# A change to a kernel

A Trainium2 kernel in raw Bass. Each change is traced through the code before it is run; then its result is given, and at the end why.

## The inputs

From the reference program:

~~~python
kernel_name = 'mk_xattn_seq_d2_seqx_r4_09ae41'
~~~

The reference program's inputs, by name, type and shape:

~~~text
x: float32 [2, 1024, 256]
ctx_1024: float32 [2, 77, 256]
L0_xattn_Wq1: float32 [256, 256]
L0_xattn_Wkv1: float32 [256, 512]
L0_xattn_Wo1: float32 [256, 256]
L0_xattn_bo1: float32 [256]
L0_xattn_Wq2: float32 [256, 256]
L0_xattn_Wkv2: float32 [256, 512]
L0_xattn_Wo2: float32 [256, 256]
L0_xattn_bo2: float32 [256]
L0_xattn_Wff1: float32 [256, 2048]
L0_xattn_bff1: float32 [2048]
L0_xattn_Wff2: float32 [1024, 256]
L0_xattn_bff2: float32 [256]
L0_xattn_ln1_s: float32 [256]
L0_xattn_ln1_b: float32 [256]
L0_xattn_ln2_s: float32 [256]
L0_xattn_ln2_b: float32 [256]
L0_xattn_ln3_s: float32 [256]
L0_xattn_ln3_b: float32 [256]
L1_xattn_Wq: float32 [256, 256]
L1_xattn_bq: float32 [256]
L1_xattn_Wk: float32 [256, 256]
L1_xattn_bk: float32 [256]
L1_xattn_Wv: float32 [256, 256]
L1_xattn_bv: float32 [256]
L1_xattn_Wfc: float32 [256, 256]
L1_xattn_bfc: float32 [256]
L1_xattn_norm_w: float32 [256]
~~~

## The kernel

This version passes the check below. Parts that the changes do not touch are left out, as marked.

~~~python
from contextlib import ExitStack
import numpy as np
import concourse.bass as bass
# ... lines 4 to 9 stand in the diff
AX = mybir.AxisListType
P = 128
B, S, D = 2, 1024, 256
T = B * S
NC = D // P
TILES = T // P
BLK = 512
BLOCKS = T // BLK
TPB = BLK // P
H, DH = 16, 16
HG = 4
GROUPS = B * H // HG
GPB = GROUPS // B
KC = S // P
CTX = 77
CTXP = 96
CTXE = CTX + 1
F = 4 * D
FC = F // P
# ... lines 29 to 40 stand in the diff
RMS_EPS = 1e-8
Q_RUNS = ((0, 2), (2, 1))
K_RUNS = ((0, 1), (1, 2))
RUNS = HT * len(Q_RUNS)
HEADS = (0, 2, 1, 3)
# ... lines 46 to 50 left out
def build(nc, a):
    with ExitStack() as ctx:
        ends, sizes = {}, {}
        def sb(name, shape, dt=F32):
            t = ctx.enter_context(nc.sbuf_tensor(name, shape, dt))
            ends[name] = nc.sbuf_base
            sizes[name] = int(np.prod(shape[1:])) * mybir.dt.size(dt)
            return t
        def over(name, old, shape, dt, start=0):
            return nc.alloc_sbuf_tensor_at(name, shape, dt, offset=ends[old] - sizes[old] + start)
        def sem(name):
# ... lines 62 to 70 stand in the diff
        xT = sb("xT", [P, NC, T])
        wkv1, wo1 = sb("wkv1", [P, NC, 2 * D]), sb("wo1", [P, NC, D])
        wq2, wkv2, wo2 = sb("wq2", [P, NC, D]), sb("wkv2", [P, NC, 2 * D]), sb("wo2", [P, NC, D])
        wff1, wff2 = sb("wff1", [P, NC, 2 * F]), sb("wff2", [P, FC, D])
        early = sb("early", [P, 5 * NC * D + 4 * 2 * D])
        wql, wkT, wvT, wfcT, wq1 = (early[:, i * NC * D:(i + 1) * NC * D].rearrange("p (c n) -> p c n", c=NC) for i in range(5))
        vstage = early[:, 5 * NC * D:5 * NC * D + 8 * D].rearrange("p (t h d) -> p t h d", t=4, h=H)
# ... lines 78 to 99 stand in the diff
        wff1_lo = over("wff1_lo", "wff1", [P, NC, 2, FC, P], F32R)
        wff1_v = wff1[:, :, :].rearrange("p c (i f n) -> p c i f n", i=2, f=FC)
        wff2_hi, wff2_lo = over("wff2_hi", "v1", [P, FC, D], F32R), over("wff2_lo", "wff2", [P, FC, D], F32R)
        x_hi = [over(f"x_hi{i}", t, [P, NC, BLK], F32R) for i, t in enumerate(("rest", "outT"))]
        x_lo = over("x_lo", "xT", [P, NC, T], F32R)
        hid = over("hid", "k2", [P, 2, BLK], F32)
        gate = vstage[:, 0:2, :, :].rearrange("p a h d -> p a (h d)")
        st = sb("st", [P, TPB, 6])
# ... lines 108 to 116 stand in the diff
            "p (r t n) -> p r t n", r=BLOCKS, t=TPB)
        p1T = sb("p1T", [P, BLOCKS, BLK])
# ... lines 119 to 124 stand in the diff
        w_in = {n: sem(f"{n}_in") for n in ("cols", "rows", "wqkv1", "wo1", "w2", "wo2", "wff", "wl1", "ctx", "k2")}
        k_in = [sem(f"k_in{i}") for i in range(2)]
        q_in = [[sem(f"q_in{h}{i}") for i in range(2)] for h in range(2)]
        v_in = [sem(f"v_in{i}") for i in range(2)]
        m_in = [sem("m_in0"), sem("m_in1")]
        q2_in = [[sem(f"q2_in{h}{i}") for i in range(4)] for h in range(2)]
        m2_in = [sem(f"m2_in{i}") for i in range(4)]
        part_out = [sem(f"part_out{i}") for i in range(RING)]
# ... lines 133 to 138 stand in the diff
        pj_full, hi_done, rest_done = (sem(n) for n in ("pj_full", "hi_done", "rest_done"))
        v_full, v_done = sem("v_full"), sem("v_done")
        su_full, su_done = sem("su_full"), sem("su_done")
        w1_hi, w1_lo, w2_split, x_hi_done, x_lo_done, hid_hi_done, hid_lo_done = (
            sem(n) for n in ("w1_hi", "w1_lo", "w2_split", "x_hi_done", "x_lo_done", "hid_hi_done", "hid_lo_done"))
        s_full, s_red = sem("s_full"), sem("s_red")
        st_full, exp_done = sem("st_full"), sem("exp_done")
        pv_done, out_copied, out_turned = sem("pv_done"), sem("out_copied"), sem("out_turned")
        m_step, m_turned, m_copied = (sem(n) for n in ("m_step", "m_turned", "m_copied"))
        rec_done, att_done = sem("rec_done"), sem("att_done")
        s2_full, s2_red = sem("s2_full"), sem("s2_red")
        y_full, y_added, bias_added = sem("y_full"), sem("y_added"), sem("bias_added")
# ... lines 151 to 157 stand in the diff
        def num(g):
            return 2 * g[0] + g[1]
        def after(g):
            return (g[0], 1) if g[1] == 0 else (g[0] + 1, 0)
        Q2_SLOT = (0, 2, 1, 3)
        def q2_slot(G, half):
            return qs[:, Q2_SLOT[G % 4], half, :, :]
        def rows_of(tile, n):
            return slice(TILE_ROWS * tile, TILE_ROWS * tile + n)
        def max_rows(tile):
            return slice(TILE_ROWS * tile + MROW, TILE_ROWS * tile + KROWS)
# ... lines 169 to 178 left out
        def proj_bank(u):
            return (4 if u < PROJ_2 else CHAIN) + u % 2
        def part(u):
            return (part_1 if u < PROJ_2 else part_2)[:, u % RING, :, 0:width(u)]
# ... lines 183 to 193 left out
        LINEAR, GATE, WIDE = 4, 5, (0, 1, 6, 7)
# ... lines 195 to 203 left out
        def st_bank(g, k, h):
            tail = isinstance(g[0], int) and g == (LAST_PAIR, 1) and k >= LEAD
            return (ST, ST + 1, 0, 1)[h] if tail else ST + h % 2
        EARLY = 2
        LEAD = 4
        PROJ = [(k, o, blk) for blk in range(2) for k in "qk" for o in range(NC)]
        PROJ_B0 = len(PROJ)
        PROJ += [("k2", o, 0) for o in range(NC)]
        PROJ_K2 = len(PROJ)
        PROJ += [(k, o, blk) for blk in range(2, BLOCKS) for k in "qk" for o in range(NC)]
        PROJ_2 = len(PROJ)
        PROJ += [("q2", o, blk) for blk in range(BLOCKS) for o in range(NC)]
        FIRST_PAIR = 2
# ... lines 217 to 222 stand in the diff
            for _ in range(n):
                next(chain)
        def parts_stored(eng, upto):
            for slot in range(RING):
                eng.wait_ge(part_out[slot], 16 * len(range(slot, upto, RING)))
        @block.sync
        def _(eng):
# ... lines 230 to 235 left out
            eng.dma_start(cols[:, :], a["cols"]).then_inc(w_in["cols"], 16)
            eng.dma_start(wq1[:, :, :], chunks(a["Wq1"])).then_inc(w_in["wqkv1"], 16)
            eng.dma_start(wkv1[:, :, :], chunks(a["Wkv1"])).then_inc(w_in["wqkv1"], 16)
            for blk in range(1, BLOCKS):
                load_x(blk)
            eng.dma_start(ctxT[:, :, :], chunks(a["ctxT"])).then_inc(w_in["ctx"], 16)
            eng.dma_start(wq2[:, :, :], chunks(a["Wq2"])).then_inc(w_in["w2"], 16)
            eng.dma_start(wkv2[:, :, :], chunks(a["Wkv2"])).then_inc(w_in["w2"], 16)
            for t, n in ((wql, "Wq"), (wkT, "WkT"), (wvT, "WvT"), (wfcT, "WfcT")):
                eng.dma_start(t[:, :, :], chunks(a[n])).then_inc(w_in["wl1"], 16)
            eng.dma_start(rows[:, :, :], a["rows"].partition_broadcast(P)).then_inc(w_in["rows"], 16)
            eng.dma_start(wo1[:, :, :], chunks(a["Wo1"])).then_inc(w_in["wo1"], 16)
            def store_parts(u):
                kind, o, blk = PROJ[u]
                eng.wait_ge(rest_done, u + 1)
                slot = u % RING
                if kind == "k2":
                    dst = k2_d[o]
                elif kind == "k":
                    dst = k_d[NC * (blk // 2) + o, :, :, BLK * (blk % 2):BLK * (blk % 2) + BLK]
                else:
                    dst = {"q": q_d, "q2": q2_d}[kind][blk % 2, NC * (blk // 2) + o]
                eng.dma_start(dst.rearrange("i r n -> r i n"), part(u)).then_inc(part_out[slot], 16)
            def store_v(t):
                eng.wait_ge(v_done, t + 2)
                b, kc, pair = t // KC, t % KC, t // 2 % 2
                eng.dma_start(v_d[:, kc:kc + 2, GPB * P * b:GPB * P * b + GPB * P],
                              vstage[:, 2 * pair:2 * pair + 2, :, :].rearrange("p t h d -> p t (h d)")).then_inc(v_out[pair], 16)
            def load_stack(dst, src, gg, runs, done):
                for tile in range(HT):
                    at = HG * gg + HP * tile
# ... lines 267 to 273 stand in the diff
                def of(d):
                    return d[bass.ds(pair, 1)].rearrange("o i p n -> (o i) p n")
                load_stack(stack[:, 2 + slot, :, :], of(k_d), slot, K_RUNS, k_in[slot])
                for h in range(2):
                    load_stack(qs[:, slot, h, :, :], of(q_d[h]), slot, Q_RUNS, q_in[h][slot])
            def load_v(g):
                G, slot = num(g), g[1]
                eng.dma_start(v1[:, slot, :, :], v_d[:, :, bass.ds(P * G, P)]).then_inc(v_in[slot], 16)
            def load_max(g, half):
                G, slot = num(g), g[1]
# ... lines 284 to 290 stand in the diff
                    eng.wait_ge(v_out[s], 16 * tiles // 4)
            for blk in range(BLOCKS):
                if blk == 2:
                    parts_stored(eng, PROJ_B0)
                    eng.wait_ge(pool_step, STACK_SET)
# ... lines 296 to 310 left out
            eng.dma_start(wo2[:, :, :], chunks(a["Wo2"])).then_inc(w_in["wo2"], 16)
            eng.dma_start(wff1[:, :, :], chunks(a["Wff1"])).then_inc(w_in["wff"], 16)
            eng.dma_start(wff2[:, :, :], chunks(a["Wff2"])).then_inc(w_in["wff"], 16)
# ... lines 314 to 329 left out
            def load_q2(G, halves=(0, 1)):
                for h in halves:
                    load_stack(q2_slot(G, h), q2_d[h, G // 2], G % 2, Q_RUNS, q2_in[h][G % 4])
            def load_max_2(G):
# ... lines 334 to 340 stand in the diff
                store_parts(u)
            parts_stored(eng, half)
            load_q2(0)
# ... lines 344 to 348 left out
            for u in range(half, len(PROJ)):
# ... lines 350 to 370 left out
        def _(eng):
            done = [0]
            def alone(ins):
# ... lines 374 to 392 stand in the diff
            alone(eng.memset(p1T[:, :, :], 0.0))
            assert done[0] == CONSTS
            eng.wait_ge(w_in["rows"], 16)
            for n, row in enumerate((ROW_BO1, ROW_BO2, ROW_BFF2)):
                for blk in range(BLOCKS):
                    eng.wait_ge(tok_ready, TPB * (BLOCKS * n + blk + 1))
                    xb = x[:, TPB * blk:TPB * blk + TPB, :]
                    eng.tensor_tensor(xb, xb, rows[:, row:row + 1, :].to_broadcast([P, TPB, D]), ALU.add).then_inc(bias_added, 1)
                if n == 1:
                    eng.wait_ge(w_in["wff"], 32)
                    eng.wait_ge(pv_done, 16 * GROUPS)
                    for f in range(0, FC, 2):
                        hi, w = wff2_hi[:, f:f + 2, :], wff2[:, f:f + 2, :]
                        eng.tensor_copy(hi, w).then_inc(w2_split, 1)
                        eng.wait_ge(w2_split, f + 1)
                        eng.tensor_tensor(wff2_lo[:, f:f + 2, :], w, hi.bitcast(F32), ALU.subtract).then_inc(w2_split, 1)
                        eng.wait_ge(w2_split, f + 2)
                if n == 0:
                    parts_stored(eng, PROJ_K2)
                    for b in range(B):
                        for o in range(NC):
                            for gg in range(2):
# ... lines 415 to 421 stand in the diff
            for blk in range(BLOCKS - 1):
                for i in range(TPB * blk, TPB * blk + TPB):
                    eng.wait_ge(l_scaled, i + 1)
                    eng.tensor_tensor(x[:, i, :], x[:, i, :], rows[:, ROW_W, :], ALU.mult).then_inc(l_out, 1)
        @block.tensor
        def _(eng):
# ... lines 428 to 431 left out
            def turn(phase, blk):
# ... lines 433 to 438 left out
                elif (phase, blk) == (ATT1, BLOCKS - 1):
                    eng.wait_ge(exp_done, 64 * GROUPS)
# ... lines 441 to 451 left out
                for c in range(NC):
                    for t in range(TPB):
# ... lines 454 to 461 left out
                        mm_ = eng.transpose(ps[:, turn_bank(phase, blk, c), P * t:P * t + P], src, ident[:, :])
                    mm_.then_inc(turn_full, 1)
            def turned(phase, blk):
                eng.wait_ge(turn_done, 2 * TURNS.index((phase, blk)) + 2)
            def project(u):
# ... lines 467 to 470 left out
                if u >= 2:
                    eng.wait_ge(rest_done, u - 1)
                for c in range(NC):
                    mm_ = eng.matmul(ps[:, proj_bank(u), 0:n], w[:, c, P * o:P * o + P], src[:, c, c0:c0 + n],
                                     start=(c == 0), stop=(c == NC - 1))
                mm_.then_inc(pj_full, 1)
            def values(t):
                if t >= 2:
                    eng.wait_ge(v_done, t - 1)
                for c in range(NC):
                    mm_ = eng.matmul(ps[:, 6 + t % 2, 0:D], xT[:, c, P * t:P * t + P], wkv1[:, c, D:2 * D],
                                     start=(c == 0), stop=(c == NC - 1))
                mm_.then_inc(v_full, 1)
            def scores(g, j, first=False):
                G, slot = num(g), g[1]
                half, jj = divmod(j, 8)
                q, t = divmod(jj, TPB)
                if j == 0:
                    eng.wait_ge(k_in[slot], 16 * RUNS * (g[0] + 1))
                if j in (0, 8):
                    eng.wait_ge(q_in[half][slot], 16 * RUNS * (g[0] + 1))
                for i in range(2):
# ... lines 493 to 498 stand in the diff
                                         stack[rows_i, 2 + slot, q, BLK * kh:BLK * kh + BLK], start=True, stop=True)
                        if kh == 1:
# ... lines 501 to 517 stand in the diff
                project(u)
            turned(LN1, BLOCKS - 1)
            first_scores = (part for j in range(16 - LEAD) for part in scores((0, 0), j, first=True))
            def tile_of_scores():
# ... lines 522 to 532 left out
            def setup(m, n, terms):
# ... lines 534 to 541 left out
                for i, (lhs, rhs) in enumerate(terms):
                    mm_ = eng.matmul(ps[0:m, 6 + k % 2, 0:n], lhs, rhs, start=(i == 0), stop=(i == len(terms) - 1))
                mm_.then_inc(su_full, 1)
                tile_of_scores()
            eng.wait_ge(w_in["wl1"], 64)
            cut = [slice(CTX * b, CTX * b + CTX) for b in range(B)]
            for b in range(B):
                setup(CTX, D, [(ctxT[:, c, cut[b]], wkv2[:, c, D:2 * D]) for c in range(NC)])
            for w in (wkT, wvT):
                for o in range(NC):
                    setup(P, B * CTX, [(w[:, c, P * o:P * o + P], ctxT[:, c, :]) for c in range(NC)])
# ... lines 553 to 559 stand in the diff
            setup(P, B * CTX, [(bq_wide[:, c, :], kT[:, c, :]) for c in range(NC)])
            eng.wait_ge(w_in["rows"], 16)
            for b in range(B):
                setup(CTX, D, [(vT[:, c, cut[b]], wfcT[:, c, :]) for c in range(NC)]
                      + [(ones[0:1, 0:CTX], rows[0:1, ROW_BFC, :])])
            eng.wait_ge(su_done, SETUP_1 + SETUP_2)
            eng.wait_ge(rest_done, PROJ_2)
            def chain(n, b):
                att, ln, w = ((ATT1, LN2, wo1), (ATT2, LN3, wo2))[n]
                eng.wait_ge(w_in[("wo1", "wo2")[n]], 16)
# ... lines 570 to 575 left out
                for i in range(KC):
# ... lines 577 to 580 left out
                    for c in range(NC):
                        mm_ = eng.matmul(ps[:, out_bank(k), 0:D], attT[i // TPB][:, c, P * t:P * t + P], w[:, c, :],
                                         start=(c == 0), stop=(c == NC - 1))
                    mm_.then_inc(y_full, 1)
# ... lines 585 to 595 left out
            def scores_t(g, k, h, first=False):
                G, slot = num(g), g[1]
# ... lines 598 to 605 left out
                elif h < 2:
                    eng.wait_ge(exp_done, 64 * G + 4 * k + h - 1)
# ... lines 608 to 610 left out
                eng.matmul(ps[:, st_bank(g, k, h), :], stack[rows_of(tile, KROWS), 2 + slot, q, P * kc:P * kc + P],
                           qs[rows_of(tile, KROWS), slot, half, q, :], start=True, stop=True).then_inc(st_full, 1)
            def weigh(g, k):
                G, slot = num(g), g[1]
                half, kc = divmod(k, KC)
                eng.wait_ge(exp_done, 64 * G + 4 * k + 4)
                if k == 0:
                    eng.wait_ge(v_in[slot], 16 * (g[0] + 1))
                if kc == 0 and not (isinstance(G, int) and G == 0 and half == 0):
                    eng.wait_ge(out_copied, 2 * G + half)
                for h in range(HG):
                    mm_ = eng.matmul(ps[32 * h:32 * h + 32, PV, :], v1[:, slot, kc, 32 * h:32 * h + 32],
                                     probs[:, k % 2, h, :], start=(kc == 0), stop=(kc == KC - 1))
                mm_.then_inc(pv_done, 1)
            def turn_out(e, half, m_before):
                eng.wait_ge(out_copied, e + 1)
                eng.wait_ge(m_copied, m_before)
                for t in range(TPB):
                    mm_ = eng.transpose(ps[:, MISC, P * t:P * t + P], outT[:, half, P * t:P * t + P], ident[:, :])
                mm_.then_inc(out_turned, 1)
            def turn_max(g, half):
# ... lines 632 to 638 stand in the diff
                four = scores(lead_g, j) if lead or k < LEAD else iter(())
                for h, n in enumerate((3, 1, 0, 0)):
                    scores_t(g, k, h, first)
                    for _ in range(n):
# ... lines 643 to 645 left out
                    elif h == 2 and not first:
                        weigh(before(g), 15)
                if k == 1 and not first:
# ... lines 649 to 677 left out
            def scores_2(G, m):
                b, slot = G // GPB, Q2_SLOT[G % 4]
# ... lines 680 to 685 left out
                for q in range(HP):
                    for t in (t0, t0 + 1):
                        c = CTXE * (2 * q + t - t0)
                        for tile in range(HT):
                            mm_ = eng.matmul(ps[:, tile, c:c + CTXE], qs[rows_of(tile, ROWS), slot, half, q, P * t:P * t + P],
                                             k2[rows_of(tile, ROWS), b, G % GPB, q, 0:CTXE], start=True, stop=True)
                mm_.then_inc(s2_full, 1)
            def scores_t2(G, n):
                b, (half, h) = G // GPB, divmod(n, HG)
                if n == 0:
# ... lines 696 to 702 stand in the diff
                eng.wait_ge(exp_done, 64 * GROUPS + UNITS * G + 4 * half + 4)
                eng.wait_ge(out_copied, 2 * GROUPS + 2 * G + half)
                for h in range(HG):
                    mm_ = eng.matmul(ps[32 * h:32 * h + 32, PV, :], v2[0:CTXP, b, G % GPB, 32 * h:32 * h + 32],
                                     probs[0:CTXP, half, h, :], start=True, stop=True)
                mm_.then_inc(pv_done, 1)
            def turn_out_2(G, half):
# ... lines 710 to 713 left out
                for t in range(TPB):
                    mm_ = eng.transpose(ps[:, MISC, P * t:P * t + P], outT[:, half, P * t:P * t + P], ident[:, :])
                mm_.then_inc(out_turned, 1)
# ... lines 717 to 723 stand in the diff
                if G + 2 < GROUPS and n % 2 == 0:
                    scores_2(G + 2, n // 2)
                if n == 0 and G >= 1:
# ... lines 727 to 737 left out
            eng.wait_ge(w_in["k2"], 16 * RUNS * B * GPB)
# ... lines 739 to 752 left out
            def widen(n):
# ... lines 754 to 760 left out
                for i, bank, read, full in ((1, GATE, gate_done, ff_gate), (0, LINEAR, hid_done, ff_full)):
                    if n >= 1:
                        eng.wait_ge(read, n)
                    for c in range(NC):
# ... lines 765 to 767 left out
                        mm_ = eng.matmul(ps[:, bank, :], wl, xh[:, c, :], start=False, stop=(c == NC - 1))
                    mm_.then_inc(full, 1)
            def narrow(n):
# ... lines 771 to 775 left out
                for t in range(TPB):
# ... lines 777 to 780 left out
                    mm_ = eng.matmul(out, hl, w2h, start=False, stop=(f == FC - 1))
# ... lines 782 to 785 left out
            def l1_scores(blk):
                turned(X3, blk)
                b = blk // 2
                for t in range(TPB):
                    for c in range(NC):
                        i = TPB * blk + t
                        mm_ = eng.matmul(ps[:, CHAIN, CTX * t:CTX * t + CTX], xT[:, c, P * i:P * i + P],
                                         g1[:, c, CTX * b:CTX * b + CTX], start=(c == 0), stop=(c == NC - 1))
                mm_.then_inc(l_full, 1)
            def l1_turn(blk):
# ... lines 796 to 798 left out
                for t in range(TPB):
                    mm_ = eng.transpose(ps[0:CTX, LINEAR + blk % 2, P * t:P * t + P], s1[:, blk, t, :], ident[:, :])
# ... lines 801 to 842 left out
        def _(eng):
            def turn_copy(phase, blk):
                for c in range(NC):
                    eng.wait_ge(turn_full, 2 * TURNS.index((phase, blk)) + c + 1)
                    src = ps[:, turn_bank(phase, blk, c), :]
                    if phase in (ATT1, ATT2):
                        eng.activation(attT[blk % 2][:, c, :], src, ACT.Copy).then_inc(turn_done, 1)
                    elif phase == X3:
                        eng.activation(xT[:, c, BLK * blk:BLK * blk + BLK], src, ACT.Copy).then_inc(turn_done, 1)
                    else:
                        i = COL_LN + 4 * (LN1, LN2, LN3).index(phase)
                        eng.activation(xT[:, c, BLK * blk:BLK * blk + BLK], src, ACT.Identity,
                                       scale=cols[:, i + c:i + c + 1], bias=cols[:, i + 2 + c:i + 3 + c]).then_inc(turn_done, 1)
            def high(u):
                n, slot = width(u), u % RING
# ... lines 858 to 875 stand in the diff
                for i in range(TPB):
                    u = first_of(blk) + i
                    high(u)
                    values(TPB * blk + i)
                    if blk < 2 and i == 1:
                        turn_copy(LN1, blk + 1)
            def max_copy(e, half):
                eng.wait_ge(m_turned, e + 1)
                eng.activation(mT[0:PARTS * HG * TPB, half, :], ps[0:PARTS * HG * TPB, MISC, 0:P], ACT.Copy).then_inc(m_copied, 1)
            su = [0]
            def setup_done(dst, m, n, bias=None, view=lambda v: v):
# ... lines 887 to 890 left out
                if bias is None:
                    eng.activation(dst, src, ACT.Copy).then_inc(su_done, 1)
                else:
                    eng.activation(dst, src, ACT.Identity, bias=bias).then_inc(su_done, 1)
            eng.wait_ge(pool_step, CONSTS)
# ... lines 896 to 925 left out
            def exps(g, k, pr, first=False):
                G = num(g)
                for h in (2 * pr, 2 * pr + 1):
# ... lines 929 to 935 stand in the diff
                eng.activation(outT[:, half, :], ps[:, PV, :], ACT.Copy).then_inc(out_copied, 1)
            def step(g, k, lead=True, first=False):
                G = num(g)
                if k == 1 and not first:
# ... lines 940 to 942 left out
                exps(g, k, 0, first)
# ... lines 944 to 947 left out
                exps(g, k, 1, first)
# ... lines 949 to 953 left out
                if lead:
                    for k in range(LEAD):
                        step(after(g), k)
# ... lines 957 to 962 stand in the diff
                self_group((gp, 0))
                self_group((gp, 1))
            self_group((LAST_PAIR, 0))
            self_group((LAST_PAIR, 1), lead=False, chain=chain(0, 0))
            out_copy(2 * GROUPS - 1, 1)
            def w1_high(f):
                eng.activation(wff1_hi[:, :, :, f, :], wff1_v[:, :, :, f, :], ACT.Copy).then_inc(w1_hi, 1)
            def x_high(blk):
# ... lines 971 to 974 left out
                eng.wait_ge(turn_done, 2 * TURNS.index((LN3, blk)) + 2)
                eng.activation(x_hi[blk % 2][:, :, :], xT[:, :, BLK * blk:BLK * blk + BLK],
                               ACT.Copy).then_inc(x_hi_done, 1)
            def max_copy_2(G):
                eng.wait_ge(m_turned, 2 * GROUPS + G + 1)
                if G >= 2:
                    eng.wait_ge(m2_in[(G - 2) % 4], 16 * HT * ((G - 2) // 4 + 1))
                eng.activation(mT[0:PARTS * HG * KC, G % 2, :], ps[0:PARTS * HG * KC, MISC, 0:P], ACT.Copy).then_inc(m_copied, 1)
            def exp_2(G, n):
                half, h = divmod(n, HG)
# ... lines 985 to 991 stand in the diff
                eng.wait_ge(out_turned, EARLY + e - 1)
                eng.activation(outT[:, half, :], ps[:, PV, :], ACT.Copy).then_inc(out_copied, 1)
            def cross_unit(G, n):
# ... lines 995 to 1087 left out
        def _(eng):
# ... lines 1089 to 1093 left out
            def link(ins):
                eng.wait_ge(dve_step, begin(ins))
# ... lines 1096 to 1101 left out
            def root_steps(v, y, w, h, scale, e, ready=None):
# ... lines 1103 to 1107 left out
                for i in range(3):
# ... lines 1109 to 1112 left out
                    ins = eng.scalar_tensor_tensor(out=y, in0=w, scalar=1.5, in1=y, op0=ALU.add, op1=ALU.mult)
                    if i == 2 and ready is not None:
                        ins.then_inc(ready, 1)
# ... lines 1116 to 1127 left out
            def norm_steps(n, blk):
# ... lines 1129 to 1131 left out
                for t in range(TPB):
                    i = TPB * blk + t
                    eng.tensor_scalar(tok[:, i, :], x[:, i, :], mv[:, s, t, 0:1], rstd[:, s, t:t + 1],
                                      ALU.subtract, ALU.mult).then_inc(tok_ready, 1)
                    yield
            def norm(n, blk):
                for _ in norm_steps(n, blk):
                    pass
# ... lines 1140 to 1147 stand in the diff
                eng.wait_ge(s_full, 32 * G + 2 * j + i + 1)
                k = HP * TPB * (1 - i) + jj
                eng.tensor_reduce(mm[:, half, k:k + 1], ps[:, 2 * i:2 * i + 2, :], AX.XY, ALU.max).then_inc(s_red, 1)
            def reduce_(g, j):
                for i in range(2):
                    reduce_tile(g, j, i)
# ... lines 1154 to 1174 stand in the diff
                    u = first_of(blk) + i
                    remainder(u)
                    if i < 2:
                        stats(0, blk + 2, 2 * i)
# ... lines 1179 to 1184 stand in the diff
            eng.wait_ge(w_in["cols"], 16)
            for c in range(NC):
                eng.tensor_scalar(bq_wide[:, c, :], ones[:, :], cols[:, COL_BQ + c:COL_BQ + c + 1], None,
                                  ALU.mult).then_inc(c_bq, 1)
# ... lines 1189 to 1204 left out
            def add(n, i):
# ... lines 1206 to 1257 left out
            def attended(g, half):
# ... lines 1259 to 1267 left out
                dst = by_group[:, start:start + n] if isinstance(start, int) else by_group[:, bass.ds(start, n)]
                dst = dst.rearrange("p (t x) -> p t x", t=TPB)[:, :, 64 * g[1]:64 * g[1] + 64].rearrange("p t (h d) -> p t h d", h=HG)
# ... lines 1270 to 1289 left out
            def w1_low(f):
                lo, w, hi = (v[:, :, :, f, :] for v in (wff1_lo, wff1_v, wff1_hi))
                eng.wait_ge(w1_hi, f + 1)
                eng.tensor_tensor(lo, w, hi.bitcast(F32), ALU.subtract).then_inc(w1_lo, 1)
            def x_low(blk):
                cut = slice(BLK * blk, BLK * blk + BLK)
                eng.wait_ge(x_hi_done, blk + 1)
                eng.tensor_tensor(x_lo[:, :, cut], xT[:, :, cut], x_hi[blk % 2][:, :, :].bitcast(F32), ALU.subtract).then_inc(x_lo_done, 1)
            def reduce_2(G, m):
# ... lines 1299 to 1301 left out
                dst = mm[:, G % 2, :].rearrange("p (a f q t) -> p a f q t", a=HT, f=2, q=HP)[:, :, half, :, t0:t0 + 2]
# ... lines 1303 to 1440 left out
~~~

## The check

Each version is built for the chip and then run in the instruction-level simulator with its race detector on. The run must end, and the outputs must be finite and agree with the reference within bounds. A version can fail by a data race, a semaphore race, a deadlock, NaN or inf, wrong values, a read of memory that it has not written, or a refusal by the build. The simulator fills memory that was never written with NaN and refuses most reads of bytes that still belong to an earlier tile.

## Change 1, to the kernel above

~~~diff
--- before.py
+++ after.py
@@ -4,6 +4,7 @@
 from concourse import mybir
 F32 = mybir.dt.float32
 F32R = mybir.dt.float32r
+F16 = mybir.dt.float16
 I32 = mybir.dt.int32
 ACT = mybir.ActivationFunctionType
 ALU = mybir.AluOpType
@@ -29,12 +30,14 @@
 TILE_ROWS, HT = 64, 2
 HP = HG // HT
 PARTS = 2
-RING = 4
+RING = 8
 HID_RING = 4
 FF_LAG = 3
 ROWS = 3 * DH
 MROW = ROWS
 KROWS = ROWS + PARTS
+M_UNIT = 2.0 ** -15
+BOUND_BITS = 202
 SCALE = 64 ** -0.5
 L1_SCALE = 1.0 / 16.0
 LN_EPS = 1e-5
@@ -62,9 +65,9 @@
             return ctx.enter_context(nc.semaphore(name))
         def scratch(name, shape, dt):
             return nc.dram_tensor(name, shape, dt).ap()
-        q_d, q2_d = (scratch(n, [2, B * NC, PARTS, P, BLK], F32) for n in ("q_parts", "q2_parts"))
-        k_d = scratch("k_parts", [B * NC, PARTS, P, S], F32)
-        k2_d = scratch("k2_parts", [NC, PARTS, P, B * CTX], F32)
+        q_d, q2_d = (scratch(n, [2, B * NC, PARTS, P, BLK], F16) for n in ("q_parts", "q2_parts"))
+        k_d = scratch("k_parts", [B * NC, PARTS, P, S], F16)
+        k2_d = scratch("k2_parts", [NC, PARTS, P, B * CTX], F16)
         v_d = scratch("v_groups", [P, KC, GROUPS * P], F32)
         x = sb("x", [P, TILES, D])
         tok = sb("tok", [P, TILES, D])
@@ -78,22 +81,22 @@
         ctxT = sb("ctxT", [P, NC, B * CTX])
         cols = sb("cols", [P, N_COLS])
         rows = sb("rows", [P, 5, D])
-        ident = sb("ident", [P, P])
+        ident, identh = sb("ident", [P, P]), sb("identh", [P, P], F16)
         ones = sb("ones", [P, P])
         bq_wide = sb("bq_wide", [P, NC, P])
-        stack = sb("stack", [P, 4, HP, S], F32R)
+        stack = sb("stack", [P, 8, HP, S], F16)
         qs = stack[:, :, :, :].rearrange("p s h n -> p s (h n)").rearrange("p s (f h n) -> p s f h n", f=2, h=HP)
-        k2 = sb("k2", [P, B, GPB, HP, CTXP], F32R)
+        k2 = sb("k2", [P, B, GPB, HP, P], F16)
         v1 = sb("v1", [P, 2, KC, P])
         attT = (wkv1, wkv2)
         v2 = sb("v2", [P, B, GPB, P])
         rest = sb("rest", [P, 2, BLK])
         probs = sb("probs", [P, 2, HG, BLK])
         def ring(v):
-            return v[:, 0:RING * PARTS * BLK].rearrange("p (s i n) -> p s i n", s=RING, i=PARTS)
+            return v.bitcast(F16)[:, 0:RING * PARTS * BLK].rearrange("p (s i n) -> p s i n", s=RING, i=PARTS)
         part_1, part_2 = ring(probs[:, :, :, :].rearrange("p a b c -> p (a b c)")), ring(early[:, :])
         outT = sb("outT", [P, 2, BLK])
-        half_stack = 2 * HP * S * mybir.dt.size(F32R)
+        half_stack = 4 * HP * S * mybir.dt.size(F16)
         hid_hi = over("hid_hi", "stack", [P, HID_RING, BLK], F32R)
         hid_lo = over("hid_lo", "stack", [P, HID_RING, BLK], F32R, half_stack // 2)
         wff1_hi = over("wff1_hi", "stack", [P, NC, 2, FC, P], F32R, half_stack)
@@ -108,9 +111,17 @@
         mv = sb("mv", [P, 2, TPB, 2])
         var, half_var, rstd = (sb(n, [P, 2, TPB]) for n in ("var", "half_var", "rstd"))
         mm = sb("mm", [P, 2, 32])
-        mpart = sb("mpart", [P, 2, 96])
-        mT = sb("mT", [P, 2, P])
+        mpart = sb("mpart", [P, 2, 96], F16)
+        mT = sb("mT", [P, 2, P], F16)
         rec = sb("rec", [P, 2, TPB * HG])
+        ln_sq, ln_both = sb("ln_sq", [P, 8]), sb("ln_both", [P, 2, NC])
+        wide = rest[:, :, :].rearrange("p a n -> p (a n)")[:, 0:4 * P].rearrange("p (n c x) -> p n c x", n=2, c=NC)
+        ctx_sq = rest[:, 1, 0:NC * B * CTX].rearrange("p (c n) -> p c n", c=NC)
+        w_sq = outT[:, :, :]
+        top = sb("top", [P, 5])
+        fit = sb("fit", [P, 4])
+        fit_i = sb("fit_i", [P, 4], I32)
+        unfit = sb("unfit", [P, 2])
         kT, vT, g1, cb = (sb(n, [P, NC, B * CTX]) for n in ("kT", "vT", "g1", "cb"))
         vw = sb("vw", [P, B, D])
         s1 = probs[:, :, :, :].rearrange("p a b c -> p (a b c)")[:, 0:BLOCKS * TPB * CTX].rearrange(
@@ -119,6 +130,7 @@
         m1, nm1, sum1, r1, ss1, rms, ms, half_ms = (sb(n, [P, BLOCKS, TPB]) for n in ("m1", "nm1", "sum1", "r1", "ss1", "rms", "ms", "half_ms"))
         sq = sb("sq", [P, D])
         ps = ctx.enter_context(nc.psum_tensor("ps", [P, 8, BLK], F32))
+        ps_h = ps[:, 7, :].bitcast(F16)
         ST, PV, MISC = 4, 6, 7
         CHAIN = 2
         x_in = [sem(f"x_in{i}") for i in range(BLOCKS)]
@@ -133,6 +145,7 @@
         v_out = [sem(f"v_out{i}") for i in range(2)]
         y_out = sem("y_out")
         pool_step, c_bq = sem("pool_step"), sem("c_bq")
+        wide_done, w_squared, tops_full, tops_read, fit_done = (sem(n) for n in ("wide_done", "w_squared", "tops_full", "tops_read", "fit_done"))
         dve_step = sem("dve_step")
         var_ready, tok_ready = sem("var_ready"), sem("tok_ready")
         turn_full, turn_done = sem("turn_full"), sem("turn_done")
@@ -151,7 +164,7 @@
         ff_gate, ff_full, narrowed, gate_done, hid_done = sem("ff_gate"), sem("ff_full"), sem("narrowed"), sem("gate_done"), sem("hid_done")
         l_full, l_added, l_max, l_exp, l_turned, l_pT, l_pv, l_y, l_sq, l_root, l_scaled, l_out, l_last = (
             sem(f"l_{n}") for n in ("full", "added", "max", "exp", "turned", "pT", "pv", "y", "sq", "root", "scaled", "out", "last"))
-        IDENTS_SET, V_PADS_SET, STACK_SET, CONSTS = 2, 4, 8, 15
+        IDENTS_SET, V_PADS_SET, STACK_SET, CONSTS = 5, 7, 10, 17
         block = ctx.enter_context(nc.Block())
         LN1, ATT1, LN2, ATT2, LN3, X3 = range(6)
         LAST_PAIR = GROUPS // 2 - 1
@@ -217,6 +230,11 @@
         SETUP_1, SETUP_2 = 6, 5
         def first_of(blk):
             return TPB * blk if blk < 2 else PROJ_K2 + TPB * (blk - 2)
+        def fits_of(u):
+            return 1 if PROJ[u][0] in ("q", "k") else 3
+        def fit_of(u):
+            i = ("q", "k", "q2", "k2").index(PROJ[u][0])
+            return fit[:, i:i + 1]
         def width(u):
             return B * CTX if PROJ[u][0] == "k2" else BLK
         def advance(chain, n):
@@ -267,7 +285,7 @@
                     for i, n in runs:
                         rows = src[0:n].rearrange("i (r h) n -> (i r) h n", r=DH)[:, at:at + HP, :]
                         row = TILE_ROWS * tile + DH * i
-                        eng.dma_start(dst[row:row + DH * n, :, :].bitcast(F32).rearrange("r h n -> r (h n)"),
+                        eng.dma_start(dst[row:row + DH * n, :, :].rearrange("r h n -> r (h n)"),
                                       rows.rearrange("r h n -> r (h n)")).then_inc(done, 16)
             def load_group(g):
                 pair, slot = g
@@ -284,7 +302,7 @@
                 eng.wait_ge(m_copied, 2 * G + half + 1)
                 n = PARTS * HP * TPB
                 for tile in range(HT):
-                    eng.dma_start(qs[max_rows(tile), slot, half, :, :].bitcast(F32).rearrange("i h n -> i (h n)"),
+                    eng.dma_start(qs[max_rows(tile), slot, half, :, :].rearrange("i h n -> i (h n)"),
                                   mT[n * tile:n * tile + n, half, :]).then_inc(m_in[half], 16)
             def v_stored(tiles):
                 for s in range(2):
@@ -334,7 +352,7 @@
                 eng.wait_ge(m_copied, 2 * GROUPS + G + 1)
                 n = PARTS * HP * KC
                 for tile in range(HT):
-                    eng.dma_start(stack[max_rows(tile), Q2_SLOT[G % 4], :, :].bitcast(F32).rearrange("i h n -> i (h n)"),
+                    eng.dma_start(stack[max_rows(tile), Q2_SLOT[G % 4], :, :].rearrange("i h n -> i (h n)"),
                                   mT[n * tile:n * tile + n, G % 2, :]).then_inc(m2_in[G % 4], 16)
             half = PROJ_2 + 2 * NC
             for u in range(PROJ_2, half):
@@ -374,19 +392,20 @@
                 done[0] += 1
                 ins.then_inc(pool_step, 1)
                 eng.wait_ge(pool_step, done[0])
-            alone(eng.memset(ident[:, :], 0.0))
-            alone(eng.affine_select(out=ident[:, :], in_=ident[:, :], compare_op=ALU.not_equal, fill=1.0, base=0,
-                                    pattern=[[-1, P]], channel_multiplier=1))
+            alone(eng.memset(ones[:, :], 1.0))
+            for t in (ident, identh):
+                alone(eng.memset(t[:, :], 0.0))
+                alone(eng.affine_select(out=t[:, :], in_=t[:, :], compare_op=ALU.not_equal, fill=1.0, base=0,
+                                        pattern=[[-1, P]], channel_multiplier=1))
             alone(eng.memset(vstage[:, :, :, :], 0.0))
             alone(eng.memset(vstage[:, :, :, DH:DH + 1], 1.0))
-            alone(eng.memset(ones[:, :], 1.0))
             alone(eng.memset(mpart[:, :, :], 0.0))
             upper = [slice(TILE_ROWS * tile + 32, TILE_ROWS * tile + 64) for tile in range(HT)]
             for half in upper:
-                alone(eng.memset(stack[half, 2:4, :, :].bitcast(F32), 1.0))
-            alone(eng.memset(k2[:, :, :, :, :].bitcast(F32), 0.0))
+                alone(eng.memset(stack[half, 2:4, :, :], 1.0 / M_UNIT))
+            alone(eng.memset(k2[:, :, :, :, :], 0.0))
             for half in upper:
-                alone(eng.memset(k2[half, :, :, :, 0:CTX].bitcast(F32), 1.0))
+                alone(eng.memset(k2[half, :, :, :, 0:CTX], 1.0 / M_UNIT))
             alone(eng.memset(v2[:, :, :, :], 0.0))
             alone(eng.memset(v2[0:CTX, :, :, :].rearrange("p b g (h d) -> p (b g) h d", h=HG)[:, :, :, DH:DH + 1], 1.0))
             alone(eng.memset(vw[:, :, :], 0.0))
@@ -415,7 +434,7 @@
                                 for tile in range(HT):
                                     for i, m in K_RUNS:
                                         row, at = TILE_ROWS * tile + DH * i, HG * gg + HP * tile
-                                        eng.dma_start(k2[row:row + DH * m, b, 2 * o + gg, :, 0:CTX].bitcast(F32),
+                                        eng.dma_start(k2[row:row + DH * m, b, 2 * o + gg, :, 0:CTX],
                                                       k2_d[o, 0:m, :, CTX * b:CTX * b + CTX].rearrange(
                                                           "i (r h) n -> (i r) h n", r=DH)[:, at:at + HP, :]
                                                       ).then_inc(w_in["k2"], 16)
@@ -493,6 +512,8 @@
                     n = 32 * G + 2 * j + i
                     if not (first and n < 2):
                         eng.wait_ge(s_red, n - 1)
+                    if first and n == 0:
+                        eng.wait_ge(tops_read, 2)
                     rows_i = rows_of(1 - i, ROWS)
                     for kh in range(2):
                         mm_ = eng.matmul(ps[:, 2 * i + kh, :], qs[rows_i, slot, half, q, P * t:P * t + P],
@@ -501,17 +522,38 @@
                             mm_.then_inc(s_full, 1)
                         yield
             eng.sem_inc(out_turned, EARLY)
+            def tops(n):
+                eng.wait_ge(wide_done, 2 * NC)
+                eng.wait_ge(w_squared, n + 1)
+                for c in range(NC):
+                    if n == 0:
+                        mm_ = eng.matmul(ps[:, 6, :], wide[:, 0, c, :], w_sq[:, c, :], start=(c == 0), stop=(c == NC - 1))
+                    else:
+                        eng.matmul(ps[:, 0, 0:D], wide[:, 1, c, :], w_sq[:, c, 0:D], start=(c == 0), stop=(c == NC - 1))
+                if n == 0:
+                    mm_.then_inc(tops_full, 1)
+                    return
+                for c in range(NC):
+                    eng.matmul(ps[:, 1, 0:D], ones[:, :], w_sq[:, c, D:2 * D], start=(c == 0), stop=(c == NC - 1))
+                for c in range(NC):
+                    mm_ = eng.matmul(ps[:, 1, D:D + B * CTX], ones[:, :], ctx_sq[:, c, :], start=(c == 0), stop=(c == NC - 1))
+                mm_.then_inc(tops_full, 1)
             eng.wait_ge(pool_step, IDENTS_SET)
             turn(LN1, 0)
             eng.wait_ge(w_in["wqkv1"], 32)
+            tops(0)
             for blk in range(2):
                 turned(LN1, blk)
                 for i in range(TPB):
                     project(first_of(blk) + i)
+                    if blk == 0 and i == 0:
+                        eng.wait_ge(tops_read, 1)
                     values(TPB * blk + i)
                     if i == 1:
                         turn(LN1, blk + 1)
             turn(LN1, BLOCKS - 1)
+            turned(LN1, BLOCKS - 2)
+            tops(1)
             eng.wait_ge(w_in["ctx"], 16)
             eng.wait_ge(w_in["w2"], 32)
             for u in range(PROJ_B0, PROJ_K2):
@@ -553,7 +595,7 @@
             eng.wait_ge(su_done, SETUP_1)
             eng.wait_ge(pool_step, CONSTS)
             eng.wait_ge(m_step, 2)
-            eng.transpose(ps[0:96, MISC, 0:P], mpart[:, 0, :], ident[:, :]).then_inc(m_turned, 1)
+            eng.transpose(ps_h[0:96, 0:P], mpart[:, 0, :], identh[:, :]).then_inc(m_turned, 1)
             eng.wait_ge(c_bq, NC)
             for o in range(NC):
                 setup(P, B * CTX, [(wql[:, c, P * o:P * o + P], kT[:, c, :]) for c in range(NC)])
@@ -632,7 +674,7 @@
                 e = 2 * num(g) + half
                 eng.wait_ge(m_step, 2 * e + 2)
                 eng.wait_ge(att_done, EARLY + e - 1)
-                eng.transpose(ps[0:96, MISC, 0:P], mpart[:, half, :], ident[:, :]).then_inc(m_turned, 1)
+                eng.transpose(ps_h[0:96, 0:P], mpart[:, half, :], identh[:, :]).then_inc(m_turned, 1)
             def step(g, k, lead=True, first=False):
                 G = num(g)
                 lead_g, j = (g, k + 16 - LEAD) if k < LEAD else (after(g), k - LEAD)
@@ -696,7 +738,7 @@
                     eng.wait_ge(m2_in[G % 4], 16 * HT * (G // 4 + 1))
                 eng.wait_ge(exp_done, 64 * GROUPS + UNITS * G + n - 1)
                 tile, q = divmod(HEADS[h], HP)
-                eng.matmul(ps[0:CTXP, ST + h % 2, :], k2[rows_of(tile, KROWS), b, G % GPB, q, :],
+                eng.matmul(ps[0:CTXP, ST + h % 2, :], k2[rows_of(tile, KROWS), b, G % GPB, q, 0:CTXP],
                            qs[rows_of(tile, KROWS), Q2_SLOT[G % 4], half, q, :], start=True, stop=True).then_inc(st_full, 1)
             def weigh_2(G, half):
                 b = G // GPB
@@ -717,7 +759,7 @@
             def turn_max_2(G):
                 eng.wait_ge(m_step, 4 * GROUPS + 2 * G + 2)
                 eng.wait_ge(att_done, EARLY + 2 * GROUPS + max(2 * G - 3, 0))
-                eng.transpose(ps[0:96, MISC, 0:P], mpart[:, G % 2, :], ident[:, :]).then_inc(m_turned, 1)
+                eng.transpose(ps_h[0:96, 0:P], mpart[:, G % 2, :], identh[:, :]).then_inc(m_turned, 1)
             def cross_unit(G, n):
                 if G < GROUPS:
                     scores_t2(G, n)
@@ -858,18 +900,28 @@
                 eng.wait_ge(pj_full, u + 1)
                 if u >= RING:
                     eng.wait_ge(part_out[slot], 16 * (u // RING))
-                eng.activation(part(u)[:, 0, :].bitcast(F32R), ps[:, proj_bank(u), 0:n], ACT.Copy).then_inc(hi_done, 1)
+                eng.wait_ge(fit_done, fits_of(u))
+                eng.activation(part(u)[:, 0, :], ps[:, proj_bank(u), 0:n], ACT.Copy, scale=fit_of(u)).then_inc(hi_done, 1)
             def values(t):
                 eng.wait_ge(v_full, t + 1)
                 if t >= 4 and t % 2 == 0:
                     eng.wait_ge(v_out[t // 2 % 2], 16 * (t // 4))
                 eng.activation(vstage[:, t % 4, :, 0:DH], ps[:, 6 + t % 2, 0:D].rearrange("p (h d) -> p h d", h=H),
                                ACT.Copy).then_inc(v_done, 1)
+            eng.wait_ge(w_in["wqkv1"], 32)
+            eng.activation(w_sq[:, :, 0:D], wq1[:, :, :], ACT.Square)
+            eng.activation(w_sq[:, :, D:2 * D], wkv1[:, :, 0:D], ACT.Square).then_inc(w_squared, 1)
             eng.wait_ge(w_in["cols"], 16)
             turn_copy(LN1, 0)
             eng.wait_ge(pool_step, V_PADS_SET)
             for blk in range(BLOCKS):
                 if blk == 2:
+                    eng.wait_ge(w_in["w2"], 32)
+                    eng.wait_ge(w_in["ctx"], 16)
+                    eng.wait_ge(tops_full, 1)
+                    eng.activation(w_sq[:, :, 0:D], wq2[:, :, :], ACT.Square)
+                    eng.activation(w_sq[:, :, D:2 * D], wkv2[:, :, 0:D], ACT.Square)
+                    eng.activation(ctx_sq, ctxT[:, :, :], ACT.Square).then_inc(w_squared, 1)
                     turn_copy(LN1, BLOCKS - 1)
                     for u in range(PROJ_B0, PROJ_K2):
                         high(u)
@@ -929,7 +981,7 @@
                     eng.wait_ge(st_full, 64 * G + 4 * k + h + 1)
                     if h == 0 and not (first and k < 2):
                         eng.wait_ge(pv_done, 16 * G + k - 1)
-                    eng.activation(probs[:, k % 2, HEADS[h], :], ps[:, st_bank(g, k, h), :], ACT.Exp, scale=SCALE).then_inc(exp_done, 1)
+                    eng.activation(probs[:, k % 2, HEADS[h], :], ps[:, st_bank(g, k, h), :], ACT.Exp, scale=unfit[:, 0:1]).then_inc(exp_done, 1)
             def out_copy(e, half):
                 eng.wait_ge(pv_done, 8 * e + 8)
                 eng.wait_ge(out_turned, EARLY + e - 1)
@@ -957,6 +1009,7 @@
             parts_stored(eng, PROJ_2)
             for s in range(2):
                 eng.wait_ge(v_out[s], 16 * TILES // 4)
+            eng.wait_ge(fit_done, 4)
             for k in range(LEAD):
                 step((0, 0), k, first=True)
             with eng.Fori(0, LAST_PAIR) as gp:
@@ -985,7 +1038,7 @@
                 eng.wait_ge(st_full, 64 * GROUPS + UNITS * G + n + 1)
                 if h == 0:
                     eng.wait_ge(pv_done, 16 * GROUPS + max(2 * G + half - 1, 0))
-                eng.activation(probs[0:CTXP, half, HEADS[h], :], ps[0:CTXP, ST + h % 2, :], ACT.Exp, scale=SCALE).then_inc(exp_done, 1)
+                eng.activation(probs[0:CTXP, half, HEADS[h], :], ps[0:CTXP, ST + h % 2, :], ACT.Exp, scale=unfit[0:CTXP, 1:2]).then_inc(exp_done, 1)
             def out_copy_2(G, half):
                 e = 2 * GROUPS + 2 * G + half
                 eng.wait_ge(pv_done, 16 * GROUPS + 2 * G + half + 1)
@@ -1140,8 +1193,8 @@
             def remainder(u):
                 n = width(u)
                 eng.wait_ge(hi_done, u + 1)
-                eng.tensor_tensor(part(u)[:, 1, :].bitcast(F32R), ps[:, proj_bank(u), 0:n], part(u)[:, 0, :],
-                                  ALU.subtract).then_inc(rest_done, 1)
+                eng.scalar_tensor_tensor(out=part(u)[:, 1, :], in0=ps[:, proj_bank(u), 0:n], scalar=fit_of(u), in1=part(u)[:, 0, :],
+                                         op0=ALU.mult, op1=ALU.subtract).then_inc(rest_done, 1)
             def reduce_tile(g, j, i):
                 G = num(g)
                 half, jj = divmod(j, 8)
@@ -1154,21 +1207,54 @@
             def split_max(e, s, n):
                 hi, lo = (mpart[:, s, 0:PARTS * n].rearrange("p (t i n) -> p t i n", t=HT, i=PARTS)[:, :, i, :] for i in range(PARTS))
                 m = mm[:, s, 0:n].rearrange("p (t n) -> p t n", t=HT)
-                eng.tensor_scalar(hi.bitcast(F32R), m, -1.0, None, ALU.mult).then_inc(m_step, 1)
+                eng.tensor_scalar(hi, m, -M_UNIT, None, ALU.mult).then_inc(m_step, 1)
                 eng.wait_ge(m_step, 2 * e + 1)
-                eng.scalar_tensor_tensor(out=lo.bitcast(F32R), in0=m, scalar=-1.0, in1=hi,
+                eng.scalar_tensor_tensor(out=lo, in0=m, scalar=-M_UNIT, in1=hi,
                                          op0=ALU.mult, op1=ALU.subtract).then_inc(m_step, 1)
             def maxima(g, half):
                 G = num(g)
                 e = 2 * G + half
                 eng.wait_ge(s_red, 32 * G + 16 * half + 16)
                 split_max(e, half, 16)
+            def widen_cols():
+                eng.wait_ge(w_in["cols"], 16)
+                link(eng.tensor_tensor(ln_sq[:, :], cols[:, 0:8], cols[:, 0:8], ALU.mult))
+                both = ln_sq[:, :].rearrange("p (n i c) -> p n i c", n=2, i=2)
+                link(eng.tensor_tensor(ln_both[:, :, :], both[:, :, 0, :], both[:, :, 1, :], ALU.add))
+                eng.wait_ge(pool_step, 1)
+                for n in range(2):
+                    for c in range(NC):
+                        eng.tensor_scalar(wide[:, n, c, :], ones[:, :], ln_both[:, n, c:c + 1], None, ALU.mult).then_inc(wide_done, 1)
+            def fit_scales(n):
+                eng.wait_ge(tops_full, n + 1)
+                cut = slice(2 * n, 2 * n + 2)
+                if n == 0:
+                    ins = eng.tensor_reduce(top[:, 0:2], ps[:, 6, :].rearrange("p (a n) -> p a n", a=2), AX.X, ALU.max)
+                    ins.then_inc(tops_read, 1)
+                    eng.wait_ge(tops_read, 1)
+                else:
+                    link(eng.tensor_reduce(top[:, 2:3], ps[:, 0, 0:D], AX.X, ALU.max))
+                    link(eng.tensor_reduce(top[:, 3:4], ps[:, 1, 0:D], AX.X, ALU.max))
+                    eng.tensor_reduce(top[:, 4:5], ps[:, 1, D:D + B * CTX], AX.X, ALU.max).then_inc(tops_read, 1)
+                    eng.wait_ge(tops_read, 2)
+                    link(eng.tensor_scalar(top[:, 3:4], top[:, 3:4], top[:, 4:5], 1.0 / (2 * D), ALU.mult, ALU.mult))
+                link(eng.tensor_scalar(top[:, cut], top[:, cut], 2.0 * D, None, ALU.mult))
+                link(eng.tensor_scalar(fit_i[:, cut], top[:, cut].bitcast(I32), 2.0 ** -24, None, ALU.mult))
+                link(eng.tensor_scalar(fit[:, cut].bitcast(I32), fit_i[:, cut], -(2.0 ** 23), BOUND_BITS * 2.0 ** 23, ALU.mult, ALU.add))
+                eng.sem_inc(fit_done, 1)
+                link(eng.tensor_tensor(unfit[:, n:n + 1], fit[:, 2 * n:2 * n + 1], fit[:, 2 * n + 1:2 * n + 2], ALU.mult))
+                link(eng.reciprocal(unfit[:, n:n + 1], unfit[:, n:n + 1]))
+                link(eng.tensor_scalar(unfit[:, n:n + 1], unfit[:, n:n + 1], SCALE, None, ALU.mult))
+                eng.sem_inc(fit_done, 1)
             eng.sem_inc(att_done, EARLY)
             for blk in range(2):
                 eng.wait_ge(x_in[blk], 16)
                 for t in range(TPB):
                     stats(0, blk, t)
                 norm(0, blk)
+                if blk == 0:
+                    widen_cols()
+                    fit_scales(0)
             for blk in range(2):
                 eng.wait_ge(x_in[blk + 2], 16)
                 for i in range(TPB):
@@ -1179,6 +1265,7 @@
                         stats(0, blk + 2, 2 * i + 1)
                     if i == 2:
                         norm(0, blk + 2)
+            fit_scales(1)
             for u in range(PROJ_B0, PROJ_K2):
                 remainder(u)
             eng.wait_ge(pool_step, CONSTS)
~~~

### Trace

1. Hunks in order.
- F16, RING 4 to 8, M_UNIT and BOUND_BITS are set.
- DRAM scratch q_d, q2_d, k_d, k2_d become F16.
- identh is new. stack becomes [P,8,HP,S] F16, k2 becomes [P,B,GPB,HP,P] F16, and the part rings are bitcast to F16.
- mpart and mT become F16. New small tiles appear, with wide and ctx_sq on rest and w_sq on outT.
- ps_h is PSUM bank 7 viewed as F16. Five semaphores are new, and the pool constants become 5, 7, 10, 17.
- fits_of and fit_of are added, and DMA bitcasts are dropped.
- Pool memsets are reordered; the ones rows become 1/M_UNIT.
- The tensor queue gains tops(0) and tops(1) on banks 6, 0 and 1, and three max transposes now write ps_h.
- The scalar queue gains three Squares and fit scales in high; the Exps take unfit.
- The vector queue changes remainder and split_max and adds widen_cols and fit_scales.

2. Pool counts. ones is 1; ident and identh give 2 to 5; vstage 6 and 7; mpart 8; two stack halves 9 and 10; k2 11 to 13; v2 14 and 15; vw 16; p1T 17. The constants 5, 7, 10, 17 agree. `eng.wait_ge(pool_step, 1)` in widen_cols therefore covers ones.

3. Overlays. stack is 8·2·1024·2 = 32768 bytes, as before. half_stack is 16384, hid_hi and hid_lo take 8192 each, and wff1_hi takes 16384 at 16384. k2 is 2·4·2·128·2 = 4096 bytes, and hid is 2·512·4 = 4096, an exact fit. The F16 ring is 8·2·512·2 = 16384 bytes, and probs is 2·4·512·4 = 16384. hid_lo now lies on slots 2 and 3 rather than 0 and 1. Slot 3 is last read by G=7. The lines that place widen after the last cross unit are left out, so this stays unjudged.

4. Can the new fit chain deadlock? The vector queue runs norm(0,0), then widen_cols (wide_done reaches 4 = 2·NC), then waits for tops_full 1. The tensor queue reaches tops(0) after turn(LN1,0), needing wide_done 4 and w_squared 1. The scalar queue gives w_squared before its first turn_copy. fit_scales(0) raises fit_done to 2; high(0) needs 1. For n=1, the scalar queue at blk 2 needs tops_full 1 and raises w_squared to 2; tops(1) needs turned(LN1,2), which turn_copy in blk 1 gave. fit_scales(1) follows the remainders of blocks 0 and 1, then raises fit_done to 4; high on k2 needs 3 and the steps need 4. No cycle.

5. Are the shared PSUM banks ordered? tops(0) writes bank 6; `values(0)`, the next user of bank 6, waits tops_read 1. tops(1) writes banks 0 and 1; the first scores wait tops_read 2. w_sq is rewritten only after tops_full 1. turn_bank is left out, so banks of the concurrent LN1 turn are not checked.

6. Is the scale arithmetic sound? top·512 has exponent field E; times 2^-24 gives about E/2 as an integer r. The fit bits are (202−r)·2^23, a power of two. With a bound of 2^L, r is about 63.5+L, so fit·bound is about 2^11.5. That is below the fp16 maximum, so high does not overflow. remainder has one PSUM tensor and one SBUF tensor, with an fp32 pointer scalar; the PSUM page of the Trainium skill permits one PSUM tensor input per Vector instruction.

7. The max path. Writer: `eng.transpose(ps_h[0:96, 0:P], mpart[:, half, :], identh[:, :])`. ps_h is fp16, so 128 columns fill bytes 0 to 255 of bank 7. The Trainium skill's PSUM page says a transpose of 2-byte elements writes two slots as one 4-byte word, each at its own address for unit step, even length and a start on a 4-byte boundary. The words therefore hold packed fp16 pairs.

8. Who reads them? `max_copy` is printed and no hunk touches it: `eng.activation(mT[0:PARTS * HG * TPB, half, :], ps[0:PARTS * HG * TPB, MISC, 0:P], ACT.Copy)`. ps is F32, so this reads bytes 0 to 511 as 128 fp32 values. max_copy_2 likewise reads `ps[0:PARTS * HG * KC, MISC, 0:P]`. Does any hunk rewrite either? The hunks at 858 and 929 lie on both sides of max_copy, and those at 957 and 985 on both sides of max_copy_2. None does.

9. What lands in mT? Column j below 64 is the fp32 whose high half is fp16 token 2j+1 and whose low half is token 2j. Columns 64 to 127 are older contents of bank 7; values(t) with t odd wrote columns 0 to 255 there on all partitions, so they are not unwritten memory. Both reader and writer keep m_turned and m_copied, so no race arises from the wider read.

10. Magnitudes. A typical q is about bound/2^4.5, hence about 2^7 after scaling, k likewise. A 16-term dot product is about 2^16, and its maximum over 1024 keys is about 2^17 to 2^18.5. Times M_UNIT, hi is about −4 to −13. Take −8: fp16 0xC800. Read as the top half of an fp32, the exponent field is 0x90 = 144, so the value is −2^17 or beyond, which exceeds 65504. Converted to F16 mT it becomes −inf. Take −4: 0xC400 gives −2^9; values up to just below −8 give up to about −2^16.

11. load_max puts these into rows 48 and 49 of each 64-row tile of qs, and scores_t multiplies them by 32768. −inf gives a score of −inf for every key of that query; Exp gives 0 in all 1024 positions. The denominator, from the ones column of vstage, is 0, and its reciprocal times 0 is NaN. A finite −2^9 becomes −2^24 against scores near 2^17, which with real scores of order 1 also underflows Exp to 0. Thousands of query-head pairs pass through this path, so some maximum of 8 or more in an odd token is practically sure.

12. Would the build refuse? An fp32 read of bank 7 is aligned and legal for the scalar engine, and an F16 transpose output from F16 input is the stated form. No refusal is indicated.

13. Weighing. The certain fault is the pair of unchanged fp32 reads of a bank that now holds packed fp16. It is met at the first max_copy, on every schedule. The first symptom should be inf in mT and NaN in the attention output; finite wrong values are the second possibility if the conversion saturates and the sums stay nonzero. The open items in steps 3 and 5 are only possible. The forecast is a failure by NaN or inf.

Verdict before the run: it produces NaN or inf (chance of passing: 4 in 100).

### Result

The version produced NaN or inf.

~~~text
NonfiniteError: mT has 1 nonfinite elements, 0.048828125%
~~~

## Trying a fix

Steps 7 to 10 found it. 0.048828125% is 1 in 2048 elements, the size of one `load_max` read: 16 rows of `mT` by 128. `max_copy` still reads packed fp16 as fp32; `max_copy_2` has the same slip. Both need the `ps_h` view.

~~~diff
--- before.py
+++ after.py
@@ -934,5 +934,5 @@
             def max_copy(e, half):
                 eng.wait_ge(m_turned, e + 1)
-                eng.activation(mT[0:PARTS * HG * TPB, half, :], ps[0:PARTS * HG * TPB, MISC, 0:P], ACT.Copy).then_inc(m_copied, 1)
+                eng.activation(mT[0:PARTS * HG * TPB, half, :], ps_h[0:PARTS * HG * TPB, 0:P], ACT.Copy).then_inc(m_copied, 1)
             su = [0]
             def setup_done(dst, m, n, bias=None, view=lambda v: v):
@@ -1033,5 +1033,5 @@
                 if G >= 2:
                     eng.wait_ge(m2_in[(G - 2) % 4], 16 * HT * ((G - 2) // 4 + 1))
-                eng.activation(mT[0:PARTS * HG * KC, G % 2, :], ps[0:PARTS * HG * KC, MISC, 0:P], ACT.Copy).then_inc(m_copied, 1)
+                eng.activation(mT[0:PARTS * HG * KC, G % 2, :], ps_h[0:PARTS * HG * KC, 0:P], ACT.Copy).then_inc(m_copied, 1)
             def exp_2(G, n):
                 half, h = divmod(n, HG)
~~~

Both copies then read exactly the 128 fp16 values per partition that the transposes wrote, and write them to `mT` without a change of value. Counts, bank and semaphores stay the same. The first fault stopped the run before the attention and the later phases, so a race on the reused `stack`, `rest` or `outT` bytes, or a lack of precision in the fp16 parts, could still show. The scale arithmetic and the overlay sizes agree, so a pass is likely. Chance of passing: 87 in 100.

The patched version passed the check.

The two runs bear out the `max_copy` reader as the fault reported: only `load_max` reads slices of 2048 elements. `max_copy_2` has the same slip by reading the code; no run tests it alone. The patched version was not run on a chip. The patch cures the fault and gives up nothing; no other printed reader needs it. The forecast's "before the attention" is false: the maxima in `mT` come from scores of the self-attention, so that part had already begun. The message does not tell which group the slice belongs to.

## Why change 1 failed

The PSUM page of the Trainium skill states the rule: a transpose writes the input dtype uncast, and 2-byte elements go as pairs into one 4-byte word. It follows that a reader that converts the values or computes on them has to view the bank at that dtype.

The earlier passing kernel had F32 `mpart` and an F32 transpose, so writer and reader agreed. By the PSUM page a chip packs the pairs too and would be harmed.

The trace in hindsight. Steps 7 to 10 decided it: packed writer, F32 reader, overflow into F16.

Step 1 is false: "three Squares". The scalar hunks print five, two before the first `turn_copy` and three at block 2.

Step 3 is false: "rather than 0 and 1". Old slots were 8192 bytes, so `hid_lo` at 8192 covered slot 1 alone.

Step 10 is false: "up to about −2^16". Magnitudes just below 8 reach almost 2^17, and overflow starts at 7.5, so step 11's "8 or more" is enough for an inf but more than it takes.

Step 10's size estimate was a guess, and its "−13" does not follow from its own range: 2^18.5 times 2^-15 is about 11.3. One inf in one slice suggests that most odd-token maxima there lay below 7.5.

Step 11's zero denominator and NaN were not reported, as the check stopped at `mT`. The build's acceptance settles step 12. Steps 3 and 5 left doubts on left-out lines; the patched version has the same overlays and banks, and it passed in the simulator.

To carry over. When a PE transpose's input narrows to 2 bytes and its output view narrows with it, check every reader of what it wrote in that PSUM bank for the same dtype. An F32 read of packed fp16 pairs is legal, but it does not give the fp16 values.
